# A change to a kernel

A Trainium2 kernel in Tile for eight cores. Each change is traced through the code before it is run; then its result is given, and at the end why.

## The inputs

From the reference program:

~~~python
kernel_name = 'mk_seq_postln_d1_jaxref_r8_99d7b2'
~~~

The reference program's inputs, by name, type and shape, before any split over the cores:

~~~text
L0_attn_x: bfloat16 [32, 256, 128]
L0_attn_qkv_w: bfloat16 [384, 128]
L0_attn_qkv_b: bfloat16 [384]
L0_attn_proj_w: bfloat16 [128, 128]
L0_attn_proj_b: bfloat16 [128]
L0_ffn_ln1_w: bfloat16 [128]
L0_ffn_c_attn_w: bfloat16 [128, 384]
L0_ffn_c_proj_w: bfloat16 [128, 128]
L0_ffn_ln2_w: bfloat16 [128]
L0_ffn_router_w: bfloat16 [128, 8]
L0_ffn_w1: bfloat16 [128, 2048]
L0_ffn_w2: bfloat16 [2048, 128]
~~~

## The kernel

This version passes the check below.

~~~python
import math
import numpy as np
import ml_dtypes
from concourse import mybir
import concourse.bass as bass
BF = mybir.dt.bfloat16
F16 = mybir.dt.float16
F32 = mybir.dt.float32
U32 = mybir.dt.uint32
ALU = mybir.AluOpType
ACTF = mybir.ActivationFunctionType
AX = mybir.AxisListType
NB = 4
SC = 1.0 / math.sqrt(8.0)
EPS = 1e-5
RL_MIN, RL_MAX = 1e-30, 1e30
def input_shard_spec():
    return {"L0_attn_x": (("core_a", "core_b", "hbm"), None, None)}
def _consts():
    bf = ml_dtypes.bfloat16
    c = {}
    pos = np.arange(256, dtype=np.float64)
    inv = 1.0 / 10000.0 ** (np.arange(0, 8, 2) / 8.0)
    ang = pos[:, None] * inv[None, :]
    cos = np.repeat(np.cos(ang), 2, axis=1)
    sin = np.repeat(np.sin(ang), 2, axis=1)
    sin[:, 0::2] *= -1.0
    cs = np.stack([cos, sin], 1).reshape(2, 128, 16).transpose(1, 0, 2).reshape(128, 32)
    r = np.arange(128)
    mk = np.zeros((128, 6), np.float32)
    for j in range(2):
        mk[:, j] = (r // 16) % 2 == j
    for j in range(4):
        mk[:, 2 + j] = (r // 8) % 4 == j
    hm = np.zeros((128, 8, 8), np.float32)
    for h in range(8):
        hm[h * 16 : h * 16 + 8, h, :] = 1.0
    iota = np.tile(np.arange(8, dtype=np.float32), (128, 1))
    c["cf"] = np.concatenate([cs, mk, hm.reshape(128, 64), iota], 1).astype(np.float32)
    tri = (r[None, :] >= r[:, None]).astype(np.float32)
    pool = np.zeros((128, 8), np.float32)
    pool[r, r % 8] = 1.0
    ones0 = np.zeros((128, 128), np.float32)
    ones0[0] = 1.0
    c["cb"] = np.concatenate([np.eye(128, dtype=np.float32), ones0], 1).astype(bf)
    c["cb2"] = np.concatenate([np.tile(tri, (1, 4)), pool], 1).astype(bf)
    il = np.zeros((128, 2, 2, 128), np.float16)
    for t in range(2):
        for s in range(2):
            for p in range(128):
                q = 2 * p + s - 128 * t
                if 0 <= q < 128:
                    il[q, t, s, p] = 1.0
    c["ch"] = np.concatenate([np.eye(128, dtype=np.float16), il.reshape(128, 512)], 1)
    return c
def kernel(tc, ins, outs):
    nc = tc.nc
    out = outs[0]
    ins = {k: v[tuple(slice(None) for _ in v.shape)] for k, v in ins.items()}
    x = ins["L0_attn_x"]
    cst = {k: nc.inline_tensor(v, name="c_" + k) for k, v in _consts().items()}
    V, S, G, T, SY = nc.vector, nc.scalar, nc.gpsimd, nc.tensor, nc.sync
    with (
        tc.sbuf_pool(name="const", bufs=1) as cp,
        tc.sbuf_pool(name="pers", bufs=1) as pp,
        tc.sbuf_pool(name="work", bufs=3) as wp,
        tc.sbuf_pool(name="ptile", bufs=7) as ptp,
        tc.sbuf_pool(name="hpool", bufs=6) as hp,
        tc.psum_pool(name="psS", bufs=2) as psS,
        tc.psum_pool(name="psA", bufs=1) as psA,
        tc.psum_pool(name="psM", bufs=2) as psM,
        tc.psum_pool(name="psZ", bufs=1) as psZ,
    ):
        def load(name, ap, shape, dt, eng=SY):
            t = cp.tile(shape, dt, name=name)
            eng.dma_start(out=t[:], in_=ap)
            return t
        xs = pp.tile([128, 8, 128], BF, name="xs")
        xr = x.rearrange("b (t p) c -> p b t c", p=128)
        xsv = xs[:].rearrange("p (b t) c -> p b t c", t=2)
        SY.dma_start(out=xsv[:, 0], in_=xr[:, 0])
        cb = load("cb", cst["cb"][:, :], [128, 256], BF, S)
        qkvw = cp.tile([128, 3, 128], BF, name="qkvw")
        SY.dma_start(out=qkvw[:], in_=ins["L0_attn_qkv_w"].rearrange("(k p) c -> p k c", p=128))
        brow = cp.tile([128, 384], BF, name="brow")
        prow = cp.tile([128, 128], BF, name="prow")
        G.memset(brow[:], 0.0)
        G.memset(prow[:], 0.0)
        S.dma_start(out=brow[0:1, :], in_=ins["L0_attn_qkv_b"].unsqueeze(0))
        cf = load("cf", cst["cf"][:, :], [128, 110], F32, S)
        ch = load("ch", cst["ch"][:, :], [128, 640], F16)
        cb2 = load("cb2", cst["cb2"][:, :], [128, 520], BF)
        SY.dma_start(out=xsv[:, 1:4], in_=xr[:, 1:4])
        ident, ones0 = cb[:, 0:128], cb[:, 128:256]
        ident16, ilv = ch[:, 0:128], ch[:, 128:640].rearrange("p (t s q) -> p t s q", t=2, s=2)
        csv, mk, hm, iota8 = cf[:, 0:32].rearrange("p (t k d) -> p t k d", t=2, k=2), cf[:, 32:38], cf[:, 38:102], cf[:, 102:110]
        tri, pool8 = cb2[:, 0:512], cb2[:, 512:520]
        pw = cp.tile([128, 128], BF, name="pw")
        SY.dma_start(out=pw[:], in_=ins["L0_attn_proj_w"][:, :])
        SY.dma_start(out=prow[0:1, :], in_=ins["L0_attn_proj_b"].unsqueeze(0))
        lnw = cp.tile([128, 2], BF, name="lnw")
        SY.dma_start(out=lnw[:, 0:1], in_=ins["L0_ffn_ln1_w"].unsqueeze(1))
        SY.dma_start(out=lnw[:, 1:2], in_=ins["L0_ffn_ln2_w"].unsqueeze(1))
        caw = cp.tile([128, 384], BF, name="caw")
        SY.dma_start(out=caw[:], in_=ins["L0_ffn_c_attn_w"][:, :])
        cpw = cp.tile([128, 128], BF, name="cpw")
        SY.dma_start(out=cpw[:], in_=ins["L0_ffn_c_proj_w"][:, :])
        rtw = cp.tile([128, 8], BF, name="rtw")
        SY.dma_start(out=rtw[:], in_=ins["L0_ffn_router_w"][:, :])
        w1 = cp.tile([128, 2048], BF, name="w1")
        SY.dma_start(out=w1[:], in_=ins["L0_ffn_w1"][:, :])
        w2 = cp.tile([128, 16, 128], BF, name="w2")
        SY.dma_start(out=w2[:], in_=ins["L0_ffn_w2"].rearrange("(k p) c -> p k c", p=128))
        lnwf = cp.tile([128, 2], F32, name="lnwf")
        mhalf = cp.tile([128, 2], F32, name="mhalf")
        econ = cp.tile([128, 2], F32, name="econ")
        caws = cp.tile([128, 384], F16, name="caws")
        w1s = cp.tile([128, 2048], F16, name="w1s")
        rtws = cp.tile([128, 8], F16, name="rtws")
        sh1 = cp.tile([128, 1], F32, name="sh1")
        sh2 = cp.tile([128, 1], F32, name="sh2")
        va = []
        for i in range(8):
            t = pp.tile([128, 2, 16, 9], F16, name=f"va{i}")
            va.append(t)
        rl_all = pp.tile([128, 8, 32], F32, name="rl_all")
        xT = pp.tile([128, 8, 128], BF, name="xT")
        wcat = cp.tile([128, 3, 128], BF, name="wcat")
        pwT = cp.tile([128, 128], F16, name="pwT")
        qka = [pp.tile([128, 2, 32, 16], F16, name=f"qka{i}") for i in range(2)]
        kwa = [pp.tile([128, 2, 16, 16], F16, name=f"kwa{i}") for i in range(2)]
        cna = [pp.tile([128, 2, 16, 16], F16, name=f"cna{i}") for i in range(2)]
        kq1 = [pp.tile([128, 2, 4, 256], F16, name=f"kq1{i}") for i in range(3)]
        kq2 = [pp.tile([128, 4, 256], F16, name=f"kq2{i}") for i in range(4)]
        qms = [pp.tile([128, 2, 2, 256], F16, name=f"qm{i}") for i in range(3)]
        qm2s = [pp.tile([128, 4, 256], F16, name=f"qm2{i}") for i in range(3)]
        x1s = [pp.tile([128, 2, 128], F16, name=f"x1{i}") for i in range(4)]
        xn1T = [pp.tile([128, 2, 128], F16, name=f"xn1T{i}") for i in range(4)]
        xn2T = [pp.tile([128, 2, 128], F16, name=f"xn2T{i}") for i in range(4)]
        z2s = [pp.tile([128, 2, 128], F16, name=f"z2{i}") for i in range(4)]
        gates = [pp.tile([128, 8, 2], F32, name=f"gt{i}") for i in range(4)]
        fins = [pp.tile([128, 258 if i == 2 else 256], BF, name=f"fin{i}") for i in range(4)]
        everys = [pp.tile([128, 8, 258 if i == 2 else 256], BF, name=f"every{i}") for i in range(4)]
        avs, zps = {}, {}
        sh0 = cp.tile([128, 1], F32, name="sh0")
        cmask = cp.tile([128, 128], F32, name="cmask")
        sel = cp.tile([128, 16, 128], BF, name="sel")
        onec = cp.tile([128, 1], BF, name="onec")
        def qka_init(i, eng):
            eng.memset(qka[i][:], 0.0)
            eng.memset(qka[i][:, :, 16:32, 8:9], 1.0)
        def rstd(dst, var, n):
            e = wp.tile([128, n], F32, name="rse")
            G.tensor_scalar(out=e[:], in0=var, scalar1=EPS, scalar2=1.0, op0=ALU.add, op1=ALU.mult)
            G.tensor_tensor(out=dst, in0=e[:], in1=mhalf[:, 0:n], op=ALU.pow)
        def prep_late():
            G.tensor_copy(out=lnwf[:], in_=lnw[:])
            pt = psM.tile([128, 128], BF, name="m")
            T.transpose(pt[:], pw[:], ident)
            V.tensor_copy(out=pwT[:], in_=pt[:])
            yield
            G.tensor_scalar(out=caws[:], in0=caw[:], scalar1=lnwf[:, 0:1], scalar2=1.0, op0=ALU.mult, op1=ALU.mult)
            yield
        def prep_moe():
            G.tensor_scalar(out=rtws[:], in0=rtw[:], scalar1=lnwf[:, 1:2], scalar2=1.0, op0=ALU.mult, op1=ALU.mult)
            for k in range(8):
                G.tensor_scalar(out=w1s[:, 256 * k : 256 * k + 256], in0=w1[:, 256 * k : 256 * k + 256],
                                scalar1=lnwf[:, 1:2], scalar2=1.0, op0=ALU.mult, op1=ALU.mult)
                yield
        def zero(eng, *aps):
            for ap in aps:
                eng.memset(ap, 0.0)
                yield
        def stageA1(b, exact=False):
            qk, kw, cn, kq, vb = qka[b % 2], kwa[b % 2], cna[b % 2], kq1[b % 3], va[b]
            E = V if b == 0 else G
            copy = S.copy if b < 2 else V.tensor_copy
            pt = psM.tile([128, 2, 128], BF, name="m")
            for t in range(2):
                T.transpose(pt[:, t, :], xs[:, 2 * b + t, :], ident)
            V.tensor_copy(out=xT[:, 2 * b : 2 * b + 2, :], in_=pt[:])
            if b == 0:
                pt = psM.tile([128, 3, 128], BF, name="m")
                for k in range(3):
                    T.transpose(pt[:, k, :], qkvw[:, k, :], ident)
                V.tensor_copy(out=wcat[:, 0:2], in_=pt[:, 0:2])
                S.copy(out=wcat[:, 2], in_=pt[:, 2])
            yield
            for t in range(2):
                ps = psM.tile([128, 384], F32, name="m")
                T.matmul(ps[:], lhsT=xT[:, 2 * b + t, :], rhs=wcat[:].rearrange("p k c -> p (k c)"), start=True, stop=False)
                T.matmul(ps[:], lhsT=ones0, rhs=brow[:], start=False, stop=True)
                t1 = wp.tile([128, 32, 8], F32, name="t1")
                t2 = wp.tile([128, 32, 8], F32, name="t2")
                pv = ps[:, 0:256].rearrange("p (h d) -> p h d", d=8)
                V.tensor_tensor(out=t1[:], in0=pv, in1=csv[:, t, 0, :].unsqueeze(1).to_broadcast([128, 32, 8]), op=ALU.mult)
                for o in range(2):
                    V.tensor_tensor(out=t2[:, :, o:8:2], in0=pv[:, :, 1 - o : 8 : 2],
                                    in1=csv[:, t, 1, o:8:2].unsqueeze(1).to_broadcast([128, 32, 4]), op=ALU.mult)
                copy(out=vb[:, t, :, 0:8], in_=ps[:, 256:384].rearrange("p (h d) -> p h d", d=8))
                E.tensor_tensor(out=qk[:, t, :, 0:8], in0=t1[:], in1=t2[:], op=ALU.add)
                if b > 0:
                    yield
            kk = qk[:, :, 16:32, 0:8]
            sq = wp.tile([128, 2, 16, 8], F32, name="sq")
            E.tensor_tensor(out=sq[:], in0=kk, in1=kk, op=ALU.mult)
            if b > 0:
                yield
            if b > 1:
                yield
            ps = psM.tile([128, 4, 256], F16, name="m")
            for t in range(2):
                for k in range(4):
                    T.transpose(
                        ps[:, k, 128 * t : 128 * t + 128],
                        qk[:, t, 8 * k : 8 * k + 8, :].rearrange("p h e -> p (h e)"), ident16)
            qkT = wp.tile([128, 4, 256], F16, name="qkT")
            copy(out=qkT[:], in_=ps[:])
            if not exact:
                n1 = wp.tile([128, 32], F32, name="n1")
                n2 = wp.tile([128, 32], F32, name="n2")
                n3 = wp.tile([128, 32], F32, name="n3")
                if b > 1:
                    yield
                V.tensor_reduce(out=n1[:], in_=sq[:].rearrange("p t h d -> p (t h) d"), axis=AX.X, op=ALU.add)
                V.tensor_tensor(out=n2[:], in0=n1[:], in1=n1[:], op=ALU.mult)
                V.tensor_scalar(out=n3[:], in0=n2[:], scalar1=40000.0, scalar2=None, op0=ALU.add)
                V.reciprocal(out=n3[:], in_=n3[:])
                V.tensor_tensor(out=n2[:], in0=n2[:], in1=n3[:], op=ALU.mult)
                for t in range(2):
                    E.tensor_tensor(
                        out=kw[:, t, :, 0:8], in0=qk[:, t, 16:32, 0:8],
                        in1=n2[:, 16 * t : 16 * t + 16].unsqueeze(2).to_broadcast([128, 16, 8]), op=ALU.mult)
            if b > 1:
                yield
            for g in range(4):
                (S.copy if b == 0 else V.tensor_copy)(
                    out=kq[32 * g : 32 * g + 32, :, g, :], in_=qkT[32 * g : 32 * g + 32, 2:4, :])
            qc = qkT[:, 0:2, :]
            if not exact:
                yield
                if b > 0:
                    yield
                ps = psM.tile([128, 2, 8], F32, name="m")
                for u in range(2):
                    for t in range(2):
                        T.matmul(ps[:, u, :], lhsT=kw[:, t, 8 * u : 8 * u + 8, :].rearrange("p h e -> p (h e)"),
                                 rhs=pool8, start=(t == 0), stop=(t == 1))
                kg = wp.tile([128, 2, 8, 8], F16, name="kg")
                for u in range(2):
                    V.tensor_tensor(
                        out=kg[:, u, :, :], in0=ps[:, u, :].unsqueeze(1).to_broadcast([128, 8, 8]),
                        in1=hm.rearrange("p (h g) -> p h g", g=8), op=ALU.mult)
                yield
                ps = psM.tile([128, 2, 2, 64], F32, name="m")
                for t in range(2):
                    for u in range(2):
                        T.matmul(ps[:, t, u, :], lhsT=qkT[:, u, 128 * t : 128 * t + 128],
                                 rhs=kg[:, u, :, :].rearrange("p h g -> p (h g)"), start=True, stop=True)
                V.tensor_reduce(
                    out=cn[:, :, :, 8], in_=ps[:].rearrange("p t u (h g) -> p t (u h) g", g=8),
                    axis=AX.X, op=ALU.max, negate=True)
                yield
                ps = psM.tile([128, 2, 256], F16, name="m")
                for t in range(2):
                    for u in range(2):
                        T.transpose(ps[:, u, 128 * t : 128 * t + 128],
                                    cn[:, t, 8 * u : 8 * u + 8, :].rearrange("p h e -> p (h e)"), ident16)
                qct = wp.tile([128, 2, 256], F16, name="qc")
                V.tensor_tensor(out=qct[:], in0=ps[:], in1=qkT[:, 0:2, :], op=ALU.add)
                qc = qct[:]
            for j in range(2):
                V.tensor_scalar(out=qms[b % 3][:, :, j, :], in0=qc, scalar1=mk[:, j : j + 1], scalar2=None, op0=ALU.mult)
            yield
        def add_shift(dst, h, ex, q0, last):
            for k, part in enumerate(ex):
                rhs = part[:, q0:256]
                if len(dst.shape) == 3:
                    rhs = rhs.rearrange("p (t q) -> p t q", t=2)
                T.matmul(dst, lhsT=sel[:, h, :], rhs=rhs, start=False, stop=last and k == 1)
        def row_max(b, causal):
            nm = wp.tile([128, 2, 16], F32, name="nm", bufs=1)
            for t in range(2):
                for c in range(4):
                    ps = psS.tile([128, 4, 256], F32, name="s")
                    for e in range(4):
                        if causal:
                            T.matmul(ps[:, e, :], lhsT=qm2s[b % 3][:, e, 128 * t : 128 * t + 128], rhs=kq2[b][:, c, :],
                                     start=True, stop=True)
                        else:
                            u, g, j = c // 2, 2 * (c % 2) + e // 2, e % 2
                            T.matmul(ps[:, e, :], lhsT=qms[b % 3][:, u, j, 128 * t : 128 * t + 128],
                                     rhs=kq1[b % 3][:, u, g, :], start=True, stop=True)
                    src, n = ps, 256
                    if causal:
                        src, n = wp.tile([128, 4, 256], F32, name="cs4", bufs=1), 128 * (t + 1)
                        if t:
                            V.tensor_copy(out=src[:, :, 0:128], in_=ps[:, :, 0:128])
                        V.tensor_tensor(out=src[:, :, 128 * t : n], in0=ps[:, :, 128 * t : n],
                                        in1=cmask[:].unsqueeze(1).to_broadcast([128, 4, 128]), op=ALU.add)
                    V.tensor_reduce(out=nm[:, t, 4 * c : 4 * c + 4], in_=src[:, :, 0:n], axis=AX.X, op=ALU.max, negate=True)
            hi = wp.tile([128, 2, 128], BF, name="nmh", bufs=1)
            lo = wp.tile([128, 2, 128], BF, name="nml", bufs=1)
            G.memset(hi[:], 0.0)
            G.memset(lo[:], 0.0)
            V.tensor_copy(out=hi[:, :, 0:16], in_=nm[:])
            V.tensor_tensor(out=lo[:, :, 0:16], in0=nm[:], in1=hi[:, :, 0:16], op=ALU.subtract)
            parts = []
            for k, src in enumerate((hi, lo)):
                ps = psM.tile([128, 2, 128], BF, name="m")
                for t in range(2):
                    T.transpose(ps[:, t, :], src[:, t, :], ident)
                d = wp.tile([128, 256], BF, name=f"nmT{k}", bufs=1)
                V.tensor_copy(out=d[:], in_=ps[:].rearrange("p t q -> p (t q)"))
                parts.append(d)
            return parts
        def exact_pass():
            G.memset(sh0[:], 0.0)
            G.memset(cmask[:], 0.0)
            G.affine_select(out=cmask[:], in_=cmask[:], pattern=[[-1, 128]], compare_op=ALU.is_ge, fill=-1e30,
                            base=0, channel_multiplier=1)
            for h in range(16):
                V.tensor_copy(out=sel[:, h, :], in_=ident[:, h : h + 1].to_broadcast([128, 128]))
            for b in range(NB):
                for _ in stageA1(b, exact=True):
                    pass
                ex = row_max(b, False)
                for i in range(8):
                    iterB1(b, i, ex)()
                for _ in stageC1(b):
                    pass
                ex = row_max(b, True)
                for i in range(8):
                    later, mask = iterB2(b, i, ex)
                    mask()
                    later()
                for _ in stageC2(b):
                    pass
                for q in range(4):
                    for f in iterD(b, q):
                        f()
                for _ in stageE(b):
                    pass
            for b in range(NB):
                store(b)
        def check_range():
            ok = wp.tile([128, 2, 256], F32, name="ok", bufs=1)
            rl = rl_all[:].rearrange("p s h -> p (s h)")
            G.tensor_scalar(out=ok[:, 0], in0=rl, scalar1=RL_MIN, scalar2=1.0, op0=ALU.is_gt, op1=ALU.mult)
            G.tensor_scalar(out=ok[:, 1], in0=rl, scalar1=RL_MAX, scalar2=1.0, op0=ALU.is_lt, op1=ALU.mult)
            yield
            yield
            V.tensor_reduce(out=fins[2][:, 256:257], in_=ok[:].rearrange("p a f -> p (a f)"), axis=AX.X, op=ALU.min)
            G.tensor_copy(out=fins[2][:, 257:258], in_=fins[2][:, 256:257])
            yield
        def newav(b):
            avs[b] = psA.tile([128, 2, 16, 9], F32, name="av")
        def iterB1(b, i, ex=None):
            u, g = i // 4, i % 4
            s = psS.tile([128, 2, 512], F32, name="s")
            for kb in range(2):
                T.matmul(s[:, kb, :], lhsT=kq1[b % 3][:, u, g, 128 * kb : 128 * kb + 128],
                         rhs=qms[b % 3][:, u, :, :].rearrange("p j q -> p (j q)"), start=True, stop=ex is None)
                for j in range(2 if ex else 0):
                    add_shift(s[:, kb, 256 * j : 256 * j + 256], 8 * u + 2 * g + j, ex, 0, j == 1)
            p = ptp.tile([128, 2, 2, 256], BF, name="p")
            S.activation(out=p[:].rearrange("p k j q -> p (k j q)"), in_=s[:].rearrange("p k q -> p (k q)"),
                         func=ACTF.Exp, bias=sh0[:, 0:1] if ex else sh1[:, 0:1], scale=SC)
            def later():
                if i == 0:
                    newav(b)
                av = avs[b]
                for j in range(2):
                    h = 8 * u + 2 * g + j
                    for qb in range(2):
                        for kb in range(2):
                            T.matmul(av[:, qb, h, :], lhsT=p[:, kb, j, 128 * qb : 128 * qb + 128],
                                     rhs=va[b][:, kb, h, :], start=(kb == 0), stop=(kb == 1))
            return later
        def iterB2(b, i, ex=None):
            g, jp = i // 2, i % 2
            vv, kq = va[4 + b], kq2[b]
            s = psS.tile([128, 1024], F32, name="s")
            q2 = qm2s[b % 3][:, 2 * jp : 2 * jp + 2, :]
            T.matmul(s[:, 0:512].rearrange("p (t j q) -> p t j q", t=2, j=2), lhsT=kq[:, g, 0:128],
                     rhs=q2.rearrange("p j (t q) -> p t j q", t=2), start=True, stop=ex is None)
            for j in range(2 if ex else 0):
                add_shift(s[:, 0:512].rearrange("p (t j q) -> p t j q", t=2, j=2)[:, :, j, :], 4 * g + 2 * jp + j, ex, 0, j == 1)
            T.matmul(s[:, 512:768].rearrange("p (j q) -> p j q", j=2), lhsT=kq[:, g, 128:256],
                     rhs=q2[:, :, 128:256], start=True, stop=ex is None)
            for j in range(2 if ex else 0):
                add_shift(s[:, 512 + 128 * j : 640 + 128 * j], 4 * g + 2 * jp + j, ex, 128, j == 1)
            p = ptp.tile([128, 3, 2, 128], BF, name="p")
            S.activation(out=p[:].rearrange("p a j q -> p (a j q)"), in_=s[:, 0:768], func=ACTF.Exp, bias=sh0[:, 0:1] if ex else sh2[:, 0:1], scale=SC)
            def mask():
                if jp == 0:
                    V.tensor_tensor(
                        out=p[:, 0:3:2, :, :].rearrange("p a j q -> p a (j q)"),
                        in0=p[:, 0:3:2, :, :].rearrange("p a j q -> p a (j q)"),
                        in1=tri.rearrange("p (a f) -> p a f", a=2), op=ALU.mult)
                else:
                    for a in (0, 2):
                        G.affine_select(
                            out=p[:, a, :, :], in_=p[:, a, :, :], pattern=[[0, 2], [1, 128]],
                            compare_op=ALU.is_ge, fill=0.0, base=0, channel_multiplier=-1)
            def later():
                if i == 0:
                    newav(4 + b)
                av = avs[4 + b]
                for j in range(2):
                    h = 4 * g + 2 * jp + j
                    T.matmul(av[:, 0, h, :], lhsT=p[:, 0, j, :], rhs=vv[:, 0, h, :], start=True, stop=True)
                    T.matmul(av[:, 1, h, :], lhsT=p[:, 1, j, :], rhs=vv[:, 0, h, :], start=True, stop=False)
                    T.matmul(av[:, 1, h, :], lhsT=p[:, 2, j, :], rhs=vv[:, 1, h, :], start=False, stop=True)
            return later, mask
        def iterD(b, q):
            xf = xn2T[b][:].rearrange("p t q -> p (t q)")
            s = psS.tile([128, 4, 256], F32, name="s")
            for f in range(4):
                T.matmul(s[:, f, :], lhsT=w1s[:, 128 * (4 * q + f) : 128 * (4 * q + f) + 128], rhs=xf, start=True, stop=True)
            h = hp.tile([128, 4, 256], F16, name="h")
            S.activation(out=h[:].rearrange("p f q -> p (f q)"), in_=s[:].rearrange("p f q -> p (f q)"), func=ACTF.Gelu)
            pr = hp.tile([128, 2, 2, 128], F16, name="pr")
            def later():
                ps = psM.tile([128, 2, 2, 128], F32, name="m")
                for e in range(2):
                    for t in range(2):
                        for f in range(2):
                            T.matmul(ps[:, e, t, :], lhsT=h[:, 2 * e + f, t:256:2],
                                     rhs=w2[:, 4 * q + 2 * e + f, :], start=(f == 0), stop=(f == 1))
                V.tensor_tensor(out=pr[:], in0=ps[:],
                                in1=gates[b][:, 2 * q : 2 * q + 2, :].unsqueeze(3).to_broadcast([128, 2, 2, 128]), op=ALU.mult)
                if b < 3:
                    G.tensor_tensor(out=pr[:, 0], in0=pr[:, 0], in1=pr[:, 1], op=ALU.add)
            def last():
                if q == 0:
                    z = psZ.tile([128, 2, 128], F32, name="z") if b % 2 == 1 else psA.tile([128, 2, 128], F32, name="av")
                    zps[b] = z
                    for s2 in range(2):
                        for t in range(2):
                            T.matmul(z[:, s2, :], lhsT=ilv[:, t, s2, :], rhs=z2s[b][:, t, :], start=(t == 0 and s2 == 0), stop=False)
                z = zps[b]
                n = 1 if b < 3 else 2
                for e in range(n):
                    T.matmul(z[:].rearrange("p t c -> p (t c)"), lhsT=ident16, rhs=pr[:, e].rearrange("p t c -> p (t c)"),
                             start=False, stop=(q == 3 and e == n - 1))
            return later, last
        def attn_norm(av, slot, yT):
            rl = rl_all[:, slot, :].rearrange("p (t h) -> p t h", t=2)
            V.reciprocal(out=rl, in_=av[:, :, :, 8])
            y = wp.tile([128, 2, 128], F16, name="y")
            V.tensor_tensor(
                out=y[:].rearrange("p t (h d) -> p (t h) d", d=8),
                in0=av[:].rearrange("p t h d -> p (t h) d")[:, :, 0:8],
                in1=rl_all[:, slot, :].unsqueeze(2).to_broadcast([128, 32, 8]), op=ALU.mult)
            yield
            ps = psM.tile([128, 2, 128], F16, name="m")
            for t in range(2):
                T.transpose(ps[:, t, :], y[:, t, :], ident16)
            V.tensor_copy(out=yT[:], in_=ps[:])
            yield
        def stats(src):
            st = wp.tile([128, 2, 6], F32, name="st")
            mv = wp.tile([128, 2, 2], F32, name="mv")
            for t in range(2):
                V.bn_stats(out=st[:, t, :], in_=src[:, t, :])
            for t in range(2):
                V.bn_aggr(out=mv[:, t, :], in_=st[:, t, :])
            r = wp.tile([128, 2], F32, name="r")
            rstd(r[:], mv[:, :, 1], 2)
            return mv, r
        def norm(dst, src, mv, r):
            for t in range(2):
                V.tensor_scalar(out=dst[:, t, :], in0=src[:, t, :], scalar1=mv[:, t, 0:1], scalar2=r[:, t : t + 1],
                                op0=ALU.subtract, op1=ALU.mult)
        def stageC1(b):
            yT = wp.tile([128, 2, 128], F16, name="yT")
            yield from attn_norm(avs[b], 2 * b, yT)
            z = psZ.tile([128, 2, 128], F32, name="z")
            for t in range(2):
                T.matmul(z[:, t, :], lhsT=yT[:, t, :], rhs=pwT[:], start=True, stop=False)
                T.matmul(z[:, t, :], lhsT=ident, rhs=xs[:, 2 * b + t, :], start=False, stop=False)
                T.matmul(z[:, t, :], lhsT=ones0, rhs=prow[:], start=False, stop=True)
            mv, r = stats(z)
            yield
            v2 = wp.tile([128, 2], F32, name="v2")
            G.tensor_tensor(out=v2[:], in0=r[:], in1=r[:], op=ALU.mult)
            G.tensor_scalar(out=v2[:], in0=v2[:], scalar1=-EPS, scalar2=1.0 + EPS, op0=ALU.mult, op1=ALU.add)
            yield
            r2 = wp.tile([128, 2], F32, name="r2")
            G.tensor_tensor(out=r2[:], in0=v2[:], in1=mhalf[:], op=ALU.pow)
            yield
            x1 = x1s[b]
            norm(x1, z, mv, r)
            xn = wp.tile([128, 2, 128], F16, name="xn")
            yield
            yield
            for t in range(2):
                V.tensor_scalar(out=xn[:, t, :], in0=x1[:, t, :], scalar1=r2[:, t : t + 1], scalar2=None, op0=ALU.mult)
            yield
            ps = psM.tile([128, 2, 128], F16, name="m")
            for t in range(2):
                T.transpose(ps[:, t, :], xn[:, t, :], ident16)
            xt = xn1T[b]
            V.tensor_copy(out=xt[:], in_=ps[:])
            yield
            xf = xt[:].rearrange("p t q -> p (t q)")
            ps = psM.tile([128, 2, 256], F32, name="m")
            for k in range(2):
                T.matmul(ps[:, k, :], lhsT=caws[:, 128 * k : 128 * k + 128], rhs=xf, start=True, stop=True)
            qk2 = wp.tile([128, 2, 256], F16, name="qk2")
            V.tensor_copy(out=qk2[:], in_=ps[:])
            yield
            for g in range(4):
                V.tensor_copy(out=kq2[b][32 * g : 32 * g + 32, g, :], in_=qk2[32 * g : 32 * g + 32, 1, :])
            yield
            for j in range(4):
                V.tensor_scalar(out=qm2s[b % 3][:, j, :], in0=qk2[:, 0, :], scalar1=mk[:, 2 + j : 3 + j], scalar2=None, op0=ALU.mult)
            yield
            ps = psM.tile([128, 2, 128], F32, name="m")
            for t in range(2):
                T.matmul(ps[:, t, :], lhsT=xt[:, t, :], rhs=caws[:, 256:384], start=True, stop=True)
            V.tensor_copy(out=va[4 + b][:, :, :, 0:8], in_=ps[:].rearrange("p t (h d) -> p t h d", d=8))
            yield
        def stageC2(b):
            yT = wp.tile([128, 2, 128], F16, name="yT")
            yield from attn_norm(avs[4 + b], 2 * b + 1, yT)
            z = psZ.tile([128, 2, 128], F32, name="z")
            for t in range(2):
                T.matmul(z[:, t, :], lhsT=yT[:, t, :], rhs=cpw[:], start=True, stop=False)
                T.matmul(z[:, t, :], lhsT=ident16, rhs=x1s[b][:, t, :], start=False, stop=True)
            mv, r = stats(z)
            V.tensor_tensor(out=z2s[b][:], in0=z[:], in1=x1s[b][:], op=ALU.add)
            yield
            yield
            yield
            xn = wp.tile([128, 2, 128], F16, name="xn")
            norm(xn, z, mv, r)
            yield
            ps = psM.tile([128, 2, 128], F16, name="m")
            for t in range(2):
                T.transpose(ps[:, t, :], xn[:, t, :], ident16)
            xt = xn2T[b]
            V.tensor_copy(out=xt[:], in_=ps[:])
            yield
            ps = psM.tile([128, 2, 8], F32, name="m")
            for t in range(2):
                T.matmul(ps[:, t, :], lhsT=xt[:].rearrange("p t q -> p (t q)")[:, t:256:2], rhs=rtws[:], start=True, stop=True)
            lg = wp.tile([128, 2, 8], F32, name="lg")
            V.tensor_copy(out=lg[:], in_=ps[:])
            mx = wp.tile([128, 2, 8], F32, name="mx")
            ix = wp.tile([128, 2, 8], U32, name="ix")
            for t in range(2):
                V.max(out=mx[:, t, :], in_=lg[:, t, :])
            d = wp.tile([128, 2], F32, name="gd")
            V.tensor_tensor(out=d[:], in0=mx[:, :, 1], in1=mx[:, :, 0], op=ALU.subtract)
            e2 = wp.tile([128, 2], F32, name="ge")
            G.tensor_tensor(out=e2[:], in0=econ[:], in1=d[:], op=ALU.pow)
            for t in range(2):
                V.max_index(out=ix[:, t, :], in_max=mx[:, t, :], in_values=lg[:, t, :])
            ixf = wp.tile([128, 2, 2], F32, name="ixf")
            V.tensor_copy(out=ixf[:], in_=ix[:, :, 0:2])
            yield
            if b < 3:
                yield
            g = wp.tile([128, 2, 2], F32, name="gg")
            g1 = wp.tile([128, 2], F32, name="g1")
            V.tensor_scalar(out=g1[:], in0=e2[:], scalar1=1.0, scalar2=None, op0=ALU.add)
            V.reciprocal(out=g[:, :, 0], in_=g1[:])
            V.tensor_tensor(out=g[:, :, 1], in0=e2[:], in1=g[:, :, 0], op=ALU.mult)
            gt = gates[b]
            gb = wp.tile([128, 8, 2], F32, name="gb")
            for t in range(2):
                G.tensor_scalar(out=gt[:, :, t], in0=iota8, scalar1=ixf[:, t, 0:1], scalar2=g[:, t, 0:1], op0=ALU.is_equal, op1=ALU.mult)
                G.tensor_scalar(out=gb[:, :, t], in0=iota8, scalar1=ixf[:, t, 1:2], scalar2=g[:, t, 1:2], op0=ALU.is_equal, op1=ALU.mult)
            G.tensor_tensor(out=gt[:], in0=gt[:], in1=gb[:], op=ALU.add)
            yield
        def stageE(b):
            mv, r = stats(zps[b])
            yield
            yield
            if b == 0:
                yield
            norm(fins[b][:, 0:256].rearrange("p (t c) -> p t c", t=2), zps[b], mv, r)
            yield
            send(b)
            yield
        def send(b):
            every, fin = everys[b], fins[b]
            with tc.collective(replica_groups=[list(range(8))], shared_outs=[every[:]], sems=1) as cc:
                (recv,) = cc.sems
                cc.remote_dma_broadcast_einops(
                    every[:], fin[:], remote_sem=recv, repeat="R p f -> S p R f")
                cc.wait_inc(recv, 16, acquire=[every[:]])
        def store(b):
            ov = out[:, :, :].rearrange("(r b) (p t) c -> b p r (t c)", b=NB, t=2)
            SY.dma_start(out=ov[b, :, 0:4], in_=everys[b][:, 0:4, 0:256])
            SY.dma_start(out=ov[b, :, 4:8], in_=everys[b][:, 4:8, 0:256])
        ET = mybir.EngineType
        with tc.manual_schedule(engines={ET.PE, ET.Activation, ET.DVE, ET.Pool}):
            qka_init(0, V)
            G.memset(kwa[0][:], 0.0)
            G.memset(cna[0][:], 0.0)
            V.memset(kq1[0][:], 0.0)
            G.memset(sh1[:], -25.0)
            G.memset(sh2[:], -20.0)
            G.memset(mhalf[:], -0.5)
            G.memset(econ[:], math.e)
            G.memset(onec[:], 1.0)
            for i in range(4):
                G.memset(va[i][:, :, :, 8:9], 1.0)
            qka_init(1, G)
            G.memset(kwa[1][:], 0.0)
            G.memset(cna[1][:], 0.0)
            a0, a1 = stageA1(0), stageA1(1)
            next(a0)
            next(a0)
            G.memset(kq1[1][:], 0.0)
            for _ in a0:
                next(a1)
            stream = [("B1", b, i) for b in range(4) for i in range(8)]
            stream += [("B2", b, i) for b in range(4) for i in range(8)]
            stream += [("D", b, i) for b in range(4) for i in range(4)]
            starts = {}
            def begin(at, gen, then=0):
                starts.setdefault(at, []).append((gen, then))
            begin(0, a1)
            begin(0, zero(G, kq1[2][:]))
            begin(0, prep_late())
            begin(2, stageA1(2))
            begin(6, prep_moe())
            begin(11, stageA1(3))
            begin(14, zero(G, *(kq2[i][:] for i in range(4))))
            for b in range(4):
                begin(8 * b + 10 + (b > 2), stageC1(b), (19, 26, 32, 37)[b])
                begin(43 + 8 * b + (b < 3), stageC2(b))
                begin(64 + 4 * b + (9 if b < 3 else 7), stageE(b))
            for i in range(4, 8):
                G.memset(va[i][:, :, :, 8:9], 1.0)
            begin(70, check_range())
            due, active = {}, []
            it = 0
            while it < len(stream) or active or any(k >= it for k in due) or any(k >= it for k in starts):
                if it < len(stream):
                    kind, b, i = stream[it]
                    if kind == "D":
                        l1, l2 = iterD(b, i)
                        due.setdefault(it + 2, []).append(l1)
                        due.setdefault(it + (5 if b < 3 else 4 if it < 78 else 3), []).append(l2)
                    else:
                        if kind == "B1":
                            l, lag = iterB1(b, i), 2
                        else:
                            (l, m), lag = iterB2(b, i), 4
                            due.setdefault(it + 1, []).append(m)
                        due.setdefault(it + lag + (i == 0), []).append(l)
                for f in due.pop(it, []):
                    f()
                new = starts.pop(it, [])
                for a in new + [a for a in active if it >= a[1]]:
                    if next(a[0], "end") == "end":
                        if a in active:
                            active.remove(a)
                    elif a in new:
                        active.append(a)
                it += 1
            okr = wp.tile([128, 1], F32, name="okr", bufs=1)
            okb = wp.tile([128, 1], BF, name="okb", bufs=1)
            flag = wp.tile([1, 1], mybir.dt.int32, name="flag", bufs=1)
            V.tensor_reduce(out=okr[:], in_=everys[2][:, :, 256], axis=AX.X, op=ALU.min)
            V.tensor_copy(out=okb[:], in_=okr[:])
            ps = psM.tile([1, 1], F32, name="m")
            T.matmul(ps[:], lhsT=okb[:], rhs=onec[:], start=True, stop=True)
            V.tensor_scalar(out=flag[:], in0=ps[:], scalar1=127.5, scalar2=None, op0=ALU.is_lt)
        for b in range(NB):
            store(b)
        redo = nc.values_load(flag[0:1, 0:1], min_val=0, max_val=1)
        with tc.If(redo > 0, preferred_fallthrough_block=False):
            exact_pass()
~~~

## The check

Each version is built for the chip and then run in the instruction-level simulator with its race detector on. The run must end, and the outputs must be finite and agree with the reference within bounds. A version can fail by a data race, a semaphore race, a deadlock, NaN or inf, wrong values, a read of memory that it has not written, or a refusal by the build. The simulator fills memory that was never written with NaN and refuses most reads of bytes that still belong to an earlier tile. Tile gives a tile its slot at its first write; tiles of one tag take their slots in the order in which the code first writes them, while other ready work may be reordered; a deadlock over slots is found when the kernel is built.

## Change 1, to the kernel above

~~~diff
--- before.py
+++ after.py
@@ -344,13 +344,15 @@
             for b in range(NB):
                 store(b)
         def check_range():
-            ok = wp.tile([128, 2, 256], F32, name="ok", bufs=1)
+            ok = wp.tile([128, 2], F32, name="ok", bufs=1)
             rl = rl_all[:].rearrange("p s h -> p (s h)")
-            G.tensor_scalar(out=ok[:, 0], in0=rl, scalar1=RL_MIN, scalar2=1.0, op0=ALU.is_gt, op1=ALU.mult)
-            G.tensor_scalar(out=ok[:, 1], in0=rl, scalar1=RL_MAX, scalar2=1.0, op0=ALU.is_lt, op1=ALU.mult)
-            yield
-            yield
-            V.tensor_reduce(out=fins[2][:, 256:257], in_=ok[:].rearrange("p a f -> p (a f)"), axis=AX.X, op=ALU.min)
+            V.tensor_reduce(out=ok[:, 0:1], in_=rl, axis=AX.X, op=ALU.min)
+            yield
+            V.tensor_reduce(out=ok[:, 1:2], in_=rl, axis=AX.X, op=ALU.max)
+            yield
+            G.tensor_scalar(out=ok[:, 0:1], in0=ok[:, 0:1], scalar1=RL_MIN, scalar2=1.0, op0=ALU.is_gt, op1=ALU.mult)
+            G.tensor_scalar(out=ok[:, 1:2], in0=ok[:, 1:2], scalar1=RL_MAX, scalar2=1.0, op0=ALU.is_lt, op1=ALU.mult)
+            G.tensor_tensor(out=fins[2][:, 256:257], in0=ok[:, 0:1], in1=ok[:, 1:2], op=ALU.mult)
             G.tensor_copy(out=fins[2][:, 257:258], in_=fins[2][:, 256:257])
             yield
         def newav(b):
@@ -399,10 +401,12 @@
                         in0=p[:, 0:3:2, :, :].rearrange("p a j q -> p a (j q)"),
                         in1=tri.rearrange("p (a f) -> p a f", a=2), op=ALU.mult)
                 else:
-                    for a in (0, 2):
-                        G.affine_select(
-                            out=p[:, a, :, :], in_=p[:, a, :, :], pattern=[[0, 2], [1, 128]],
-                            compare_op=ALU.is_ge, fill=0.0, base=0, channel_multiplier=-1)
+                    G.affine_select(
+                        out=p[:, 0, :, :], in_=p[:, 0, :, :], pattern=[[0, 2], [1, 128]],
+                        compare_op=ALU.is_ge, fill=0.0, base=0, channel_multiplier=-1)
+                    V.tensor_tensor(
+                        out=p[:, 2, :, :].rearrange("p j q -> p (j q)"), in0=p[:, 2, :, :].rearrange("p j q -> p (j q)"),
+                        in1=tri[:, 0:256], op=ALU.mult)
             def later():
                 if i == 0:
                     newav(4 + b)
@@ -634,10 +638,10 @@
             for b in range(4):
                 begin(8 * b + 10 + (b > 2), stageC1(b), (19, 26, 32, 37)[b])
                 begin(43 + 8 * b + (b < 3), stageC2(b))
-                begin(64 + 4 * b + (9 if b < 3 else 7), stageE(b))
+                begin(64 + 4 * b + (8 if b < 3 else 7), stageE(b))
             for i in range(4, 8):
                 G.memset(va[i][:, :, :, 8:9], 1.0)
-            begin(70, check_range())
+            begin(72, check_range())
             due, active = {}, []
             it = 0
             while it < len(stream) or active or any(k >= it for k in due) or any(k >= it for k in starts):
@@ -646,7 +650,7 @@
                     if kind == "D":
                         l1, l2 = iterD(b, i)
                         due.setdefault(it + 2, []).append(l1)
-                        due.setdefault(it + (5 if b < 3 else 4 if it < 78 else 3), []).append(l2)
+                        due.setdefault(it + (5 if it == 68 else 4 if it < 78 else 3), []).append(l2)
                     else:
                         if kind == "B1":
                             l, lag = iterB1(b, i), 2
~~~

### Trace

1. Hunks in order.
 - `check_range`: tile `ok` shrinks from [128,2,256] to [128,2] F32. Two V reductions over `rl_all` replace two wide G compares. Small G compares and a G multiply then write `fins[2][:, 256:257]`.
 - `iterB2.mask`, `jp == 1`: block 2 of `p` moves from G `affine_select` to a V multiply by `tri[:, 0:256]`; block 0 stays on G.
 - `stageE` for b<3 begins one trip earlier: 72, 76, 80. b=3 stays at 83.
 - `check_range` begins at 72, not 70.
 - `last` of stage D: lag 5 only for it==68, else 4 below 78, else 3. This touches tags "av" (psA, bufs=1), "z" (psZ, bufs=1) and "pr" (hp, bufs=6).

2. `check_range` data. `rl_all[:, slot, :]` is written in `attn_norm` for slots 2b and 2b+1. The last is slot 7, in the first trip of `stageC2(3)`, begun at 43+24=67. The first reduction sits at trip 72, so all 256 columns are written. Trip 72 writes `ok[:, 0:1]`, trip 73 writes `ok[:, 1:2]`, and trip 74 runs the G instructions. Every byte of `ok` is written before it is read.

3. Same answer? Formerly each element was tested and the minimum of the tests taken. Now min > 1e-30 times max < 1e30 is formed, which for finite positive reciprocals is the same 0 or 1. Column 256 is BF and holds 0 or 1 exactly; column 257 copies it. `send(2)` runs at trip 83 under the new start (80 stats, 81, 82 norm, 83 send), after trip 74. No undefined byte of `fins[2]` is sent.

4. Legality. V reduces [128,256] F32 in SBUF to [128,1] along X. The G operands are all SBUF, and the Trainium skill's PSUM page bars only PSUM operands there. The in-place compare has out equal to in0 on the same element. Each G instruction works on the same partitions per Q7 core, so neither the cores nor the V-to-G handover needs anything beyond the dependencies that Tile records.

5. Mask. `tri` is `cb2[:, 0:512]`, four copies of `r[None, :] >= r[:, None]`, that is q >= k. `tri[:, 0:256]` holds two copies, matching (j q) with j=2, q=128. The removed select kept elements with q − p >= 0 through `pattern=[[0, 2], [1, 128]]` and `channel_multiplier=-1`. Same set, zero elsewhere.

6. Could 0 times inf make NaN in block 2? `p` is exp(SC·s − 20) in BF, and inf would need an SC·s of about 108. The inputs to `caws` are normalised rows. The `jp == 0` branch already multiplies such blocks by `tri` for the other heads. Nothing in the code makes heads 2 and 3 of each group larger, though the values cannot be computed on the page.

7. Order of the mask. `m` is due at it+1 and `later` at it+4 (it+5 for i=0). The V multiply and the G select write disjoint blocks of `p`, and `later` reads both. The "p" tag has 7 slots: it=33 is read at 37, and its slot is next written at it=40. No shortage arises. V now waits for the exp of trip it at trip it+1, as it does for even i, and that exp precedes it in the code.

8. D, b=0: it 64..67, `last` at 68, 69, 70, 71. At 68 the "av" slot is taken. Is its former tile, `avs[7]`, finished? Its last matmuls are B2(3,7), it=63, due at 67. Due functions run before generators, so `attn_norm` of `stageC2(3)` reads it afterwards in trip 67. Reads at 67, new write at 68: free in code order. `stageE(0)` stats at 72 follow the stop matmul at 71.

9. D, b=1: it=68 gives 73; 69 gives 73; 70 gives 74; 71 gives 75. Does q=0 precede q=1 at 73? The lists are appended at trips 68 and 69, so yes. At 73 the "z" slot is taken; its former holder is z of `stageC2(3)`. Its trips: 67 y, 68 transposes, 69 z and stats, 70 and 71 empty, 72 `norm(xn, z, mv, r)`. With lag 4 the matmul at 72 would precede that norm, since due functions run first, and PE would wait for a release behind it. The `5 if it == 68` term puts it at 73, after the norm.

10. D, b=2: it=72 gives 76, then 77, 78, 79. "av" is now held by `zps[0]`. `stageE(0)`: 72 stats, 73 empty, 74 empty (`if b == 0`), 75 norm, 76 send. The norm at 75 precedes the new tile's first matmul at 76. The margin is one trip, and it depends on the changed start: beginning at 73 would have put the norm at 76, behind it.

11. D, b=3: 76 gives 80; 77 gives 81; 78 gives 81 (78+3); 79 gives 82. "z" is held by `zps[1]`; `stageE(1)` runs stats 76, 77, norm 78. Free before 80. Within 81 the order is q=1, then q=2, by append order. The stop matmul of q=3 falls at 82, and `stageE(3)` starts at 83. For b=1, stop at 75 precedes stats at 76; for b=2, 79 precedes 80.

12. Does `pr` exist in time? `later` is due at it+2, always before `last` at it+3 or more: it=79 has 81 and 82. Tag "pr" has 6 slots and a hold of at most 3 trips; "h" is held 2. `gates[3]` is written at trip 75 (73 transposes, 74 router, 75 gates, as b is not below 3) and read by `later` at 78. `xn2T[3]` from 73 is used at 76.

13. wp tags "mv" and "r", 3 slots: `stageC2(3)` holds 69 to 72, `stageE(0)` 72 to 75, `stageE(1)` 76 to 78, `stageE(2)` 80 to 82, `stageE(3)` 83 to 85. At most two are live.

14. Sends fall at 76, 79, 83, 86, in the same order on all eight cores, each sending before `cc.wait_inc`. `everys[b]` is used once in the stream, so earlier sends overwrite nothing.

15. Weighing. The deadlock candidates are the one-slot tags "av" and "z", closed by trips 75/76 and 72/73. The riskiest new access is the first matmul of `zps[1]` at 73, closed by `5 if it == 68`. What remains is the unseen numerical range of masked scores, already shared by the `jp == 0` heads. The forecast is that the version passes.

Verdict before the run: it passes the check (chance of passing: 91 in 100).

### Result

The version passed the check.

## Why change 1 passed

A near version deadlocked:

~~~text
concourse.bass_interp.DeadlockException: Deadlock detected!
Tile z_1968 (needed by I-1969, InstMatmult from kernel.py::445) is waiting for a slot of tag 'z' (without tag= or offset=, a tile's tag is its name) of pool 'psZ' (bufs=1); all of that tag's slots are held by z_1904.
If the tiles on a line above must be live at the same time, raise bufs= for their tag or give some of them another tag.
Core 0, ins I-1970, InstMatmult from kernel.py::445 deadlocked waiting for instruction I-1969, InstMatmult from kernel.py::445 to start in instruction I-1970
[cut]
~~~

From that version to this one:

~~~diff
--- before.py
+++ after.py
@@ -651,5 +651,5 @@
                         l1, l2 = iterD(b, i)
                         due.setdefault(it + 2, []).append(l1)
-                        due.setdefault(it + (4 if it < 78 else 3), []).append(l2)
+                        due.setdefault(it + (5 if it == 68 else 4 if it < 78 else 3), []).append(l2)
                     else:
                         if kind == "B1":
~~~

The deciding place is the single slot of tag "z" in `psZ` (bufs=1). In `stageC2(3)`, begun at trip 67, z is written at 69 and last read by `norm(xn, z, mv, r)` at 72. `zps[1]` takes the same slot when `last` of it==68 runs. The new line gives `5 if it == 68`, hence trip 73, one trip after that norm.

The near version had `4 if it < 78`, which puts that matmul at 72. The loop runs due functions before generators, so under `tc.manual_schedule` it stood ahead of the norm in code order. The message fits: z_1968 waits for a slot of 'z', and z_1904 holds it.

The cycle likely closes through `later` of it==70, also due at 72. Its matmuls queue behind the blocked one on PE, its V multiply into `pr` needs them, and the norm follows that multiply on V. The printed part of the message does not name this link.

The rule comes from the code and the message: a one-slot tile's last reader must not stand behind work that waits for its successor.

The "av" slot has the same one-trip margin. `stageE(0)`, now begun at 72, norms at 75, and `zps[2]` starts at 76. A deadlock over slots, like the near version's, is found when the kernel is built.

On a chip. No chip run of this version is shown, and a pass in the simulator leaves that open.

The trace in hindsight. Only one word is false: step 15 calls the first matmul of `zps[1]` at 73 a new access, but the kernel before the change, with lag 5 for b=1, already had it at 73; the new line only keeps it there. Step 9 decided it: it placed the b=1 matmul at 73, after the norm at 72, and named the lag of 4 as the fault that the near version's message then showed. It left out the link from PE back to V through the `pr` multiply. The open doubt of step 6, the range of masked scores, is settled for the test's inputs only.

To carry over. When a change shortens a lag before the first write to a one-slot tile, list the trip of the previous holder's last reader and the order inside the trip, then follow what that reader's engine waits for ahead of it.
